# A change to a kernel

A Trainium2 kernel in raw Bass. Each change is traced through the code before it is run; then its result is given, and at the end why.

## The inputs

From the reference program:

~~~python
kernel_name = 'mk_gnn_ffn_d1_gnn_r8_44c1ef'
~~~

The reference program's inputs, by name, type and shape:

~~~text
x: float32 [6250, 256]
src: int32 [100000]
dst: int32 [100000]
edge_attr_64: float32 [100000, 64]
L0_gnn_W: float32 [256, 256]
L0_gnn_A: float32 [1, 576]
L0_ffn_Wr: float32 [256, 8]
L0_ffn_br: float32 [8]
L0_ffn_W1: float32 [8, 256, 256]
L0_ffn_b1: float32 [8, 256]
L0_ffn_g1: float32 [8, 256]
L0_ffn_be1: float32 [8, 256]
L0_ffn_m1: float32 [8, 256]
L0_ffn_v1: float32 [8, 256]
L0_ffn_W2: float32 [8, 256, 256]
L0_ffn_b2: float32 [8, 256]
L0_ffn_g2: float32 [8, 256]
L0_ffn_be2: float32 [8, 256]
L0_ffn_m2: float32 [8, 256]
L0_ffn_v2: float32 [8, 256]
L0_ffn_Wo: float32 [8, 256, 256]
L0_ffn_bo: float32 [8, 256]
~~~

## The kernel

This version passes the check below. Parts that the changes do not touch are left out, as marked.

~~~python
from contextlib import ExitStack
import concourse.bass as bass
from concourse import mybir
F32 = mybir.dt.float32
F32R = mybir.dt.float32r
BF16 = mybir.dt.bfloat16
I32 = mybir.dt.int32
U32 = mybir.dt.uint32
ALU = mybir.AluOpType
ACT = mybir.ActivationFunctionType
AX = mybir.AxisListType
NODES, EDGES, F, EDIM, EXPERTS = 6250, 100000, 256, 64, 8
NB = 125
NB_HALF = (NB + 1) // 2
BLOCKS = NODES // NB
GROUPS = BLOCKS // 2
TILES = 17
CAP = TILES * 128
ROW = F + 2
KC = F // 128
SPAN = 32
ROWS_D = EDGES // SPAN
PS = 125
CB = 5
CHUNKS = BLOCKS // CB
ALPHA, LN_EPS, BN_EPS = 0.2, 1e-5, 1e-3
FAR = 1e30
HI, LO = 0, 1
STAGED = 6
PRODUCTS = ((HI, HI), (HI, LO), (LO, HI))
NT_ROUNDS = [(0, 6), (6, 12), (12, 17)]
STEPS = {
    0: [("edges", 0)],
    1: [("nt0", 0)],
    2: [("scores", 0), ("nt1", 0)],
    3: [("nt2", 0), ("colmax", 0)],
    4: [("nodemax", 0)],
    5: [("spread", 0), ("edges", 1)],
    6: [("weights", 0), ("nt0", 1)],
    7: [("scores", 1), ("nt1", 1)],
    8: [("aggregate", 0), ("nt2", 1), ("colmax", 1)],
    9: [("nodemax", 1), ("turn", 0)],
    10: [("spread", 1), ("project", 0)],
    11: [("weights", 1)],
    13: [("aggregate", 1)],
    14: [("turn", 1)],
    15: [("project", 1)],
    16: [("moments", None)],
    17: [("normalise", None)],
    19: [("turn_x", None)],
    20: [("route", None)],
    21: [("gates", None)],
    22: [("turn_w", None)],
    23: [("base", None)],
}
SLOTS = 24
def layer_order():
    out = []
    for n in range(EXPERTS + 2):
        for layer, e in ((1, n), (2, n - 1), (3, n - 2)):
            if 0 <= e < EXPERTS:
                out.append((layer, e))
    return out
LAYERS = layer_order()
def gnn_ffn_program(nc, x, src, dst, edge_attr, gnn_W, gnn_A, Wr, br, W1, b1, g1, be1, m1, v1,
                    W2, b2, g2, be2, m2, v2, Wo, bo, out):
    table = nc.dram_tensor("table", (NODES, ROW), F32, kind="Internal").ap()
# ... lines 68 to 70 left out
    with ExitStack() as ctx:
        def sb(name, shape, dt=F32):
            return ctx.enter_context(nc.sbuf_tensor(name, shape, dt))
        def sem(name):
            return ctx.enter_context(nc.semaphore(name))
        def pair(name):
            return [sem(f"{name}{q}") for q in range(2)]
        def bank(name, dt=F32):
            return ctx.enter_context(nc.psum_tensor(name, [128, 2048 // (2 if dt == BF16 else 4)], dt))
# ... lines 80 to 89 left out
        ident = sb("ident", [128, 128])
# ... lines 91 to 105 left out
        std = sb("std", [NB, 2, CB])
# ... lines 107 to 121 left out
        XC, TR = 2 * CB * F, 2 * CB * ROW
# ... lines 123 to 125 left out
        t_edge = sb("t_edge", [128, 2, TILES])
        other = sb("other", [128, 2, NB, TILES], BF16)
        masked = sb("masked", [128, NB_HALF, TILES])
        colmax = sb("colmax", [128, NB])
# ... lines 130 to 132 left out
        spread = sb("spread", [128, TILES, 2])
        logit = sb("logit", [128, TILES])
        score = sb("score", [128, TILES])
        ex = sb("ex", [128, TILES])
        wgt = sb("wgt", [128, TILES, NB])
        den = sb("den", [NB, 2])
# ... lines 139 to 144 left out
        xn = sb("xn", [NB, 2, F])
# ... lines 146 to 149 left out
        r_inv = sb("r_inv", [NB, 2])
        r_w = sb("r_w", [NB, 2, EXPERTS])
        r_wT = aggT.rearrange("p c n -> p (c n)")[0:EXPERTS, :]
        gate = sb("gate", [NB, 2, EXPERTS])
        agg = base = xn
        h1 = sb("h1", [128, 2, 2, KC, 2 * NB], F32R)
        h2 = sb("h2", [128, 2, 2, KC, 2 * NB], F32R)
        h_mem = sb("h_mem", [128, 2, 512])
# ... lines 158 to 164 left out
        R = EXPERTS * KC
# ... lines 166 to 170 left out
        SAMPLES = EDGES // PS // SPAN
        HALF = BLOCKS * SAMPLES // 2
# ... lines 173 to 177 left out
        p_agg = bank("p_agg")
        p_nt = [bank("p_nt0", BF16), bank("p_nt1", BF16)]
        p_att = bank("p_att")
        p_mix = bank("p_mix")
# ... lines 182 to 218 left out
        other_ready = pair("other_ready")
        nt_done = sem("nt_done")
        mine_ready = sem("mine_ready")
        colmax_ready = sem("colmax_ready")
        colmax_turned = sem("colmax_turned")
        node_ready = sem("node_ready")
        spread_done = sem("spread_done")
        score_ready = sem("score_ready")
        exp_ready = sem("exp_ready")
        wgt_ready = sem("wgt_ready")
        agg_done = sem("agg_done")
        den_ready = sem("den_ready")
        agg_ready = sem("agg_ready")
        agg_turned = sem("agg_turned")
# ... lines 233 to 248 left out
        base_ready = sem("base_ready")
# ... lines 250 to 257 left out
        l3_done = sem("l3_done")
        y_added = sem("y_added")
        out_stored = sem("out_stored")
        def wait(eng, semaphore, value):
            if not isinstance(value, int) or value > 0:
                eng.wait_ge(semaphore, value)
        def over_groups(eng, attention, experts, last_expert=None):
            def group(i, attend, expert):
                for s in range(SLOTS):
                    if expert:
                        experts(i - 1, *LAYERS[s])
                    if attend:
                        for what, q in STEPS.get(s, []):
                            attention(i, what, q)
                if expert and last_expert:
                    last_expert(i - 1)
            group(0, True, False)
            with eng.Fori(1, GROUPS) as i:
                group(i, True, True)
            group(GROUPS, False, True)
        block = ctx.enter_context(nc.Block())
        @block.sync
        def _(sp):
            sp.dma_start(gw, gnn_W.rearrange("(c p) f -> p c f", p=128)).then_inc(l_gnn, 16)
            sp.dma_start(a_cols[:], gnn_A[0, 0:2 * F].rearrange("(c p) -> p c", p=128), allow_slow_non_contiguous=True).then_inc(l_gnn, 16)
            sp.dma_start(a_e[:], gnn_A[0:1, 2 * F:2 * F + EDIM].broadcast_to([128, EDIM])).then_inc(l_gnn, 16)
            sp.dma_start(xc[:, 0], x_blocks[:, 0:CB, :]).then_inc(l_x[0], 16)
            sp.dma_start(dst_all, dst.rearrange("(p n) -> p n", p=PS)).then_inc(l_dst, 16)
            sp.dma_start(xc[:, 1], x_blocks[:, CB:2 * CB, :]).then_inc(l_x[1], 16)
            for n, a in enumerate((b1, g1, be1, m1, v1, b2, g2, be2, m2, v2)):
                sp.dma_start(bn_in[:, n, :], a.rearrange("e (c p) -> (e c) p", p=128)).then_inc(l_bn, 16)
            sp.dma_start(wr[:], Wr.rearrange("(c p) e -> p c e", p=128)).then_inc(l_small, 16)
            sp.dma_start(br_row[:], br.rearrange("(o e) -> o e", o=1)).then_inc(l_small, 16)
            sp.dma_start(bo_sb[:], bo).then_inc(l_small, 16)
            def store_rows(c, q, last=False):
                sp.wait_ge(table_dots, c + 1)
                sp.dma_start(table_blocks[:, bass.ds(c * CB, CB), :], tr[:, q]).then_inc(table_stored[q], 16)
                if not last:
                    sp.dma_start(xc[:, q], x_blocks[:, bass.ds(c * CB + 2 * CB, CB), :]).then_inc(l_x[q], 16)
            sp.wait_ge(consts_ready, 1)
            with sp.Fori(0, CHUNKS // 2 - 1) as i:
                sp.wait_ge(w_split, i * STAGED)
                for n in range(STAGED):
                    w, k = (W1, W2, Wo)[n % 3], n // 3
                    sp.dma_start(w_staged[:, n], w[bass.ds(i * 2 + k, 1)].rearrange("e (c p) f -> p (e c) f", p=128)).then_inc(l_w, 16)
                for q in range(2):
                    store_rows(i * 2 + q, q)
            for q in range(2):
                store_rows(CHUNKS - 2 + q, q, last=True)
            sp.wait_ge(starts_ready, 1)
            def load_edges(i, q):
                first = sp.value_load(starts[0:1, bass.ds(i * 2 + q, 1)], min_val=0, max_val=EDGES - CAP)
                for t, of in ((src_t, src), (dst_t, dst)):
                    sp.dma_start(t[:, q, :], of[bass.ds(first, CAP)].rearrange("(p j) -> p j", j=TILES)).then_inc(edges_loaded[q], 16)
                sp.dma_start(attr[:, q], edge_attr[bass.ds(first, CAP), :].rearrange("(p j) d -> p j d", j=TILES)).then_inc(edges_loaded[q], 16)
            def load_x(i, q):
                sp.dma_start(x1[:, q, :], x[bass.ds(i * (2 * NB) + q * NB, NB), :]).then_inc(x_loaded[q], 16)
            def store_out(g):
                sp.wait_ge(y_added, g * EXPERTS + EXPERTS + 1)
                sp.dma_start(out[bass.ds(g * (2 * NB), 2 * NB), :].rearrange("(q p) f -> p q f", p=NB), acc[:]).then_inc(out_stored, 16)
            def next_loads(i):
                for q in range(2):
                    sp.wait_ge(gathered[q], i * (16 * TILES))
                    sp.wait_ge(other_ready[q], i)
                    load_edges(i, q)
                for q in range(2):
                    if q == 0:
                        sp.wait_ge(base_ready, i)
                    load_x(i, q)
            for q in range(2):
                load_edges(0, q)
                load_x(0, q)
            next_loads(1)
            with sp.Fori(2, GROUPS) as i:
                next_loads(i)
                store_out(i - 2)
            store_out(GROUPS - 2)
            store_out(GROUPS - 1)
            sp.wait_ge(out_stored, 16 * (GROUPS + 1))
        @block.gpsimd
        def _(pool):
            nc.gpsimd.memset(ones[:], 1.0)
            nc.gpsimd.memset(ident[:], 0.0)
            nc.gpsimd.memset(eps_ln[:], LN_EPS)
            nc.gpsimd.memset(eps_bn[:], BN_EPS)
            nc.gpsimd.memset(two_blocks[:], float(2 * NB))
            for q in range(2):
                nc.gpsimd.memset(block_base[:, q:q + 1], float(NB * q - 2 * NB))
            nc.gpsimd.iota(bound_row_i[:], pattern=[[NB, BLOCKS]], base=0, channel_multiplier=0)
            nc.gpsimd.iota(bound_col_i[:], pattern=[[0, 1]], base=0, channel_multiplier=NB)
            nc.gpsimd.iota(ids_i, pattern=[[1, NB], [0, TILES]], base=0, channel_multiplier=0)
            pool.drain()
            nc.gpsimd.affine_select(out=ident[:], in_=ident[:], compare_op=ALU.not_equal, fill=1.0, base=0,
                                    pattern=[[-1, 128]], channel_multiplier=1)
            nc.gpsimd.tensor_copy(bound_row[:], bound_row_i[:])
            nc.gpsimd.tensor_copy(bound_col[:], bound_col_i[:])
            nc.gpsimd.tensor_copy(node_ids.rearrange("p n j -> p (n j)"), ids_i)
            pool.drain()
            nc.gpsimd.tensor_copy(ident_b[:], ident[:]).then_inc(consts_ready, 1)
            def split_weights(i):
                for n in range(STAGED):
                    pool.wait_ge(l_w, i * (16 * STAGED) + 16 * STAGED)
                    w, k = (w1, w2, wo)[n % 3], n // 3
                    e = bass.ds(i * (2 * KC) + k * KC, KC)
                    nc.gpsimd.tensor_copy(w[:, HI, e], w_staged[:, n]).then_inc(w_hi_ready, 1)
                    pool.wait_ge(w_hi_ready, i * STAGED + n + 1)
                    nc.gpsimd.tensor_tensor(w[:, LO, e], w_staged[:, n], w[:, HI, e].bitcast(F32), ALU.subtract).then_inc(w_split, 1)
            pool.wait_ge(row_ready, 1)
            nc.gpsimd.indirect_dma_start(window, None, dst_rows, bass.IndirectOffsetOnAxis(ap=row_i[:].bitcast(U32), axis=0)).then_inc(window_loaded, 16)
            with pool.Fori(0, EXPERTS // 2) as i:
                split_weights(i)
            pool.wait_ge(w_split, 3 * EXPERTS)
            for q in range(2):
                pool.wait_ge(table_stored[q], 16 * (CHUNKS // 2))
            def gather(i, q):
                wait(pool, other_ready[q], i)
                pool.wait_ge(edges_loaded[q], i * 48 + 48)
                nc.gpsimd.tensor_tensor(block_base[:, q:q + 1], block_base[:, q:q + 1], two_blocks[:], ALU.add)
                wait(pool, agg_done, i * 2 + q - 1)
                nc.gpsimd.tensor_tensor(attr[:, q], attr[:, q], a_e[:].unsqueeze(1).broadcast_to([128, TILES, EDIM]),
                                        ALU.mult).then_inc(products_ready[q], 1)
                for j in range(TILES):
                    nc.gpsimd.indirect_dma_start(
                        rows[:, q, j, :], None, table,
                        bass.IndirectOffsetOnAxis(ap=src_t[:, q, j:j + 1].bitcast(U32), axis=0)).then_inc(gathered[q], 16)
            for q in range(2):
                gather(0, q)
            with pool.Fori(1, GROUPS) as i:
                for q in range(2):
                    gather(i, q)
        @block.scalar
        def _(act):
            act.nop().then_inc(h1_ready, 1)
            act.nop().then_inc(h2_ready, 1)
            act.nop().then_inc(out_stored, 16)
            act.wait_ge(consts_ready, 1)
            act.wait_ge(l_bn, 160)
# ... lines 395 to 397 left out
            def table_chunk(c, q):
                act.wait_ge(stats_ready, c + 1)
                nc.scalar.activation(std[:, q, :], mv[:, q, :, 1], ACT.Sqrt, bias=eps_ln[0:NB, :]).then_inc(std_ready, 1)
                act.wait_ge(rstd_ready, c + 1)
                wait(act, table_stored[q], (c - q) * 8)
                for b in range(CB):
                    last = nc.scalar.activation(tr[:, q, b, 0:F], xc[:, q, b, :], ACT.Identity,
                                                bias=nmr[:, q, b:b + 1], scale=rstd[:, q, b:b + 1])
                last.then_inc(table_rows, 1)
            for q in range(2):
                table_chunk(q, q)
            with act.Fori(1, CHUNKS // 2) as i:
                for q in range(2):
                    table_chunk(i * 2 + q, q)
            def attention(i, what, q):
                b = i * 2 + (q or 0)
                if what in ("nt0", "nt1", "nt2"):
                    r = int(what[2])
                    lo, hi = NT_ROUNDS[r]
                    act.wait_ge(nt_done, b * 3 + r + 1)
                    if r == 0:
                        wait(act, spread_done, b)
                    nc.scalar.activation(mine_T[:, lo:hi, :].rearrange("p j e -> p (j e)"),
                                         p_nt[(r) % 2][0:NB, 0:(hi - lo) * 128], ACT.Copy, bias=1.0, scale=-1.0).then_inc(mine_ready, 1)
                elif what == "weights":
                    act.wait_ge(score_ready, b + 1)
                    wait(act, wgt_ready, b)
                    nc.scalar.activation(ex[:], score[:], ACT.Exp).then_inc(exp_ready, 1)
                elif what == "aggregate":
                    act.wait_ge(den_ready, b + 1)
                    wait(act, agg_turned, b)
                    nc.scalar.activation(agg[:, q, :], p_agg[0:NB, 0:F], ACT.Copy, scale=den[:, 1:2]).then_inc(agg_ready, 1)
                elif what == "turn":
                    act.wait_ge(agg_turned, b + 1)
                    nc.scalar.activation(aggT.rearrange("p c n -> p (c n)"), p_mix[:, 0:KC * NB], ACT.Copy).then_inc(aggT_ready, 1)
                elif what == "moments":
                    act.wait_ge(moments_ready, i + 1)
                    nc.scalar.activation(lnstd[:], lnmv[:, :, 1], ACT.Sqrt, bias=eps_ln[0:NB, :]).then_inc(lnstd_ready, 1)
                elif what == "turn_x":
                    act.wait_ge(x_turned, i + 1)
                    nc.scalar.activation(xT[:, HI].rearrange("p c n -> p (c n)"), p_mix[:, 0:KC * 2 * NB], ACT.Copy).then_inc(xT_hi_ready, 1)
                elif what == "route":
                    act.wait_ge(negmax_ready, i + 1)
                    for z in range(2):
                        last = nc.scalar.activation(r_exp[:, z, :], p_mix[0:NB, z * EXPERTS:(z + 1) * EXPERTS], ACT.Exp,
                                                    bias=r_negmax[:, z:z + 1], accum_out=r_sum[:, z:z + 1])
                    last.then_inc(r_exp_ready, 1)
                elif what == "turn_w":
                    act.wait_ge(w_turned, i + 1)
                    nc.scalar.activation(r_wT, p_mix[0:EXPERTS, 0:2 * NB], ACT.Copy).then_inc(wT_ready, 1)
            def experts(g, layer, e):
                n = g * EXPERTS + e
                if layer == 3:
                    return
                done, bank_, h, full, hi_ready, lo_ready = ((l1_done, p_l1, h1, h1_full, h1_hi_ready, h1_ready),
                                                            (l2_done, p_l2, h2, h2_full, h2_hi_ready, h2_ready))[layer - 1]
                act.wait_ge(lo_ready, n + 1)
                act.wait_ge(done, n + 1)
                for m in range(KC):
                    k = e * KC + m
                    last = nc.scalar.activation(h_full[:, layer - 1, m, :], bank_[:, m * 2 * NB:(m + 1) * 2 * NB], ACT.Relu,
                                                bias=bn_cols[:, 2 * layer - 1, k:k + 1], scale=bn_cols[:, 2 * layer - 2, k:k + 1])
                last.then_inc(full, 1)
                act.wait_ge(full, n + 1)
                nc.scalar.activation(h[:, e % 2, HI], h_full[:, layer - 1], ACT.Copy).then_inc(hi_ready, 1)
            act.wait_ge(bn_cols_ready, 1)
            over_groups(act, attention, experts)
        @block.vector
        def _(v):
            V = nc.vector
            v.nop().then_inc(y_added, 1)
            V.memset(tr[:, :, :, F:F + 1], 1.0)
            v.wait_ge(l_gnn, 48)
            V.tensor_copy(a_wide, a_cols[:].unsqueeze(2).broadcast_to([128, 2 * KC, 128])).then_inc(awide_ready, 1)
            def stats(c, q):
                v.wait_ge(l_x[q], (c - q) * 8 + 16)
                for b in range(CB):
                    V.bn_stats(st6[:, q, b, :], xc[:, q, b, :])
                v.drain()
                for b in range(CB):
                    last = V.bn_aggr(mv[:, q, b, :], st6[:, q, b, :])
                last.then_inc(stats_ready, 1)
            def scale(c, q):
                v.wait_ge(std_ready, c + 1)
                V.reciprocal(rstd[:, q, :], std[:, q, :])
                v.drain()
                V.scalar_tensor_tensor(out=nmr[:, q, :], in0=mv[:, q, :, 0], scalar=-1.0, in1=rstd[:, q, :],
                                       op0=ALU.mult, op1=ALU.mult).then_inc(rstd_ready, 1)
            def dot_rows(c, q):
                v.wait_ge(table_rows, c + 1)
                for b in range(CB):
                    V.tensor_tensor_reduce(junk[:, 0, :], tr[:, q, b, 0:F], u_rows[:, 0, :], 1.0, 0.0, ALU.mult, ALU.add,
                                           dots[:, q, 0, b:b + 1])
                    V.tensor_tensor_reduce(junk[:, 1, :], tr[:, q, b, 0:F], u_rows[:, 1, :], 1.0, 0.0, ALU.mult, ALU.add,
                                           dots[:, q, 1, b:b + 1])
                    v.drain()
                V.tensor_copy(tr[:, q, :, F + 1], dots[:, q, 0, :]).then_inc(table_dots, 1)
                V.tensor_copy(sdst[:, bass.ds(c * CB, CB)], dots[:, q, 1, :])
# ... lines 496 to 500 left out
            v.drain()
            V.tensor_reduce(below_n[:], below, AX.X, ALU.add).then_inc(counts_ready, 1)
            v.wait_ge(gwT_done, 1)
            V.tensor_copy(gwT.rearrange("p c f -> p (c f)"), p_l1[:, :]).then_inc(gw_copied, 1)
# ... lines 505 to 518 left out
            v.drain()
            V.tensor_scalar(start_col[:], start_col[:], float(EDGES - CAP), None, ALU.min).then_inc(start_ready, 1)
            v.wait_ge(bn_var_ready, 1)
            V.reciprocal(bn_tmp, bn_tmp)
# ... lines 523 to 533 left out
            v.wait_ge(bn_turned, 1)
            V.tensor_copy(bn_cols.rearrange("p n k -> p (n k)"), p_l3[:, 0:4 * EXPERTS * KC]).then_inc(bn_cols_ready, 1)
            dot_rows(0, 0)
            with v.Fori(0, CHUNKS // 2 - 1) as i:
# ... lines 538 to 551 left out
            V.tensor_tensor(sdst_r[:], sdst_r[:], sdst3[:, :, 1], ALU.subtract)
            v.drain()
            V.tensor_copy(sdst3[:, :, 2], sdst_r[:])
            def attention(i, what, q):
                b = i * 2 + (q or 0)
                if what == "edges":
                    v.wait_ge(products_ready[q], i + 1)
                    V.tensor_scalar(dst_l[:], dst_t[:, q, :], block_base[:, q:q + 1], None, ALU.subtract)
                    V.tensor_reduce(s_edge[:], attr[:, q], AX.X, ALU.add)
                    v.drain()
                    wait(v, nt_done, (b - 1) * 3)
                    V.tensor_tensor(other[:, q], dst_l[:].unsqueeze(1).broadcast_to([128, NB, TILES]), node_ids[:],
                                    ALU.not_equal).then_inc(other_ready[q], 1)
                elif what == "scores":
                    v.wait_ge(other_ready[q], i + 1)
                    v.wait_ge(gathered[q], i * (16 * TILES) + 16 * TILES)
                    V.tensor_tensor(t_edge[:, q, :], rows[:, q, :, F + 1], s_edge[:], ALU.add)
                    v.drain()
                    for lo, hi in ((0, NB_HALF), (NB_HALF, NB)):
                        V.scalar_tensor_tensor(out=masked[:, 0:hi - lo], in0=other[:, q, lo:hi], scalar=-FAR,
                                               in1=t_edge[:, q, :].unsqueeze(1).broadcast_to([128, hi - lo, TILES]), op0=ALU.mult, op1=ALU.add)
                        v.drain()
                        last = V.tensor_reduce(colmax[:, lo:hi], masked[:, 0:hi - lo], AX.X, ALU.max)
                        if lo == 0:
                            v.drain()
                    last.then_inc(colmax_ready, 1)
                elif what == "nodemax":
                    v.wait_ge(colmax_turned, b + 1)
                    V.tensor_reduce(node_t[:, 0:1], p_att[0:NB, 0:128], AX.X, ALU.max)
                    V.tensor_copy(node6[:, 0:3], sdst3[:, bass.ds(b, 1), :].rearrange("p o k -> p (o k)"))
                    v.drain()
# ... lines 583 to 591 left out
                    V.tensor_copy(node6[:, 4:5], node_t[:, 3:4])
                    v.drain()
                    V.tensor_tensor(node6[:, 5:6], node_t[:, 3:4], node6[:, 4:5], ALU.subtract).then_inc(node_ready, 1)
                elif what == "spread":
                    v.wait_ge(spread_done, b + 1)
                    V.tensor_reduce(spread[:], p_att[:, 128:128 + 6 * TILES].rearrange("p (j v k) -> p j v k", v=2, k=3),
                                    AX.X, ALU.add)
                    v.drain()
                    V.tensor_tensor(logit[:], t_edge[:, q, :], spread[:, :, 0], ALU.add)
# ... lines 601 to 604 left out
                    v.drain()
                    V.tensor_scalar(score[:], logit[:], 0.0, None, ALU.min).then_inc(score_ready, 1)
                elif what == "weights":
                    v.wait_ge(exp_ready, b + 1)
                    wait(v, agg_done, b)
                    V.scalar_tensor_tensor(out=wgt[:], in0=other[:, q].rearrange("p n j -> p j n"), scalar=0.0,
                                           in1=ex[:].unsqueeze(2).broadcast_to([128, TILES, NB]),
                                           op0=ALU.is_equal, op1=ALU.mult).then_inc(wgt_ready, 1)
                elif what == "aggregate":
                    v.wait_ge(agg_done, b + 1)
                    V.tensor_scalar(den[:, 0:1], p_agg[0:NB, F:F + 1], 1e-30, None, ALU.max)
                    v.drain()
                    V.reciprocal(den[:, 1:2], den[:, 0:1]).then_inc(den_ready, 1)
                elif what == "project":
                    v.wait_ge(projected, b + 1)
                    v.wait_ge(x_loaded[q], i * 16 + 16)
                    V.tensor_tensor(x1[:, q, :], p_mix[0:NB, F:2 * F], x1[:, q, :], ALU.add).then_inc(x1_ready, 1)
                elif what == "moments":
                    v.drain()
                    for z in range(2):
# ... lines 625 to 629 left out
                elif what == "normalise":
                    v.wait_ge(lnstd_ready, i + 1)
                    wait(v, x_turned, i)
                    V.reciprocal(lnr[:], lnstd[:])
                    v.drain()
                    for z in range(2):
                        last = V.tensor_scalar(xn[:, z, :], x1[:, z, :], lnmv[:, z, 0:1], lnr[:, z:z + 1], ALU.subtract, ALU.mult)
                    last.then_inc(xn_ready, 1)
                elif what == "turn_x":
                    v.wait_ge(xT_hi_ready, i + 1)
                    V.tensor_tensor(xT[:, LO].rearrange("p c n -> p (c n)"), p_mix[:, 0:KC * 2 * NB],
                                    xT[:, HI].rearrange("p c n -> p (c n)").bitcast(F32), ALU.subtract).then_inc(xT_ready, 1)
                elif what == "route":
                    v.wait_ge(routed, i + 1)
                    V.tensor_reduce(r_negmax[:], p_mix[0:NB, 0:2 * EXPERTS].rearrange("p (q e) -> p q e", q=2), AX.X, ALU.max,
                                    negate=True).then_inc(negmax_ready, 1)
                elif what == "gates":
                    v.wait_ge(r_exp_ready, i + 1)
                    V.reciprocal(r_inv[:], r_sum[:])
# ... lines 649 to 651 left out
                    last.then_inc(r_w_ready, 1)
                elif what == "base":
                    v.wait_ge(bias_done, i + 1)
                    V.tensor_tensor(base[:], p_mix[0:NB, :].rearrange("p (q f) -> p q f", q=2), x1[:], ALU.add).then_inc(base_ready, 1)
            def add_layer(g, layer, e):
                n = g * EXPERTS + e
                if layer < 3:
                    h, hi_ready, ready = ((h1, h1_hi_ready, h1_ready), (h2, h2_hi_ready, h2_ready))[layer - 1]
                    v.wait_ge(hi_ready, n + 1)
                    V.tensor_tensor(h[:, e % 2, LO], h_full[:, layer - 1], h[:, e % 2, HI].bitcast(F32), ALU.subtract).then_inc(ready, 1)
                    return
                if e == 0:
                    V.tensor_copy(gate[:], r_w[:])
                    v.drain()
                    v.wait_ge(out_stored, g * 16 + 16)
                v.wait_ge(l3_done, n + 1)
                for z in range(2):
                    last = V.scalar_tensor_tensor(out=acc[:, z, :], in0=p_l3[0:NB, z * F:(z + 1) * F], scalar=gate[:, z, e:e + 1],
                                                  in1=(base if e == 0 else acc)[:, z, :], op0=ALU.mult, op1=ALU.add)
                last.then_inc(y_added, 1)
            def experts(g, layer, e):
                s = LAYERS.index((layer, e))
                if s > 0:
                    add_layer(g, *LAYERS[s - 1])
            def last_expert(g):
                add_layer(g, *LAYERS[-1])
            over_groups(v, attention, experts, last_expert)
        @block.tensor
        def _(pe):
            T = nc.tensor
# ... lines 682 to 694 left out
            pe.wait_ge(counts_ready, 1)
            T.matmul(p_att[0:BLOCKS, 0:1], below_n[:], ones[0:PS, 0:1], start=True, stop=True).then_inc(counts_summed, 1)
            pe.wait_ge(start_ready, 1)
            T.matmul(p_att[0:1, 64:64 + BLOCKS], start_col[:], ident[0:BLOCKS, 0:BLOCKS], start=True, stop=True).then_inc(start_turned, 1)
            pe.wait_ge(bn_rows_ready, 1)
            for n in range(4):
# ... lines 701 to 704 left out
            pe.wait_ge(bn_cols_ready, 1)
            pe.wait_ge(l_small, 48)
            def attention(i, what, q):
                b = i * 2 + (q or 0)
                if what in ("nt0", "nt1", "nt2"):
                    r = int(what[2])
                    lo, hi = NT_ROUNDS[r]
                    if r == 0:
                        pe.wait_ge(other_ready[q], i + 1)
                        wait(pe, mine_ready, b * 3)
                    if r == 2:
                        pe.wait_ge(mine_ready, b * 3 + 1)
# ... lines 717 to 719 left out
                elif what == "colmax":
                    pe.wait_ge(colmax_ready, b + 1)
                    wait(pe, score_ready, b)
                    T.transpose(p_att[0:NB, 0:128], colmax[:], ident[:]).then_inc(colmax_turned, 1)
                elif what == "spread":
                    pe.wait_ge(mine_ready, b * 3 + 3)
                    pe.wait_ge(node_ready, b + 1)
                    for j in range(TILES):
                        last = T.matmul(p_att[:, 128 + 6 * j:134 + 6 * j], mine_T[:, j, :], node6[:], start=True, stop=True)
                    last.then_inc(spread_done, 1)
                elif what == "aggregate":
                    pe.wait_ge(wgt_ready, b + 1)
                    wait(pe, agg_ready, b)
                    for j in range(TILES):
                        last = T.matmul(p_agg[0:NB, 0:F + 1], wgt[:, j, :], rows[:, q, j, 0:F + 1], start=(j == 0), stop=(j == TILES - 1))
                    last.then_inc(agg_done, 1)
                elif what == "turn":
                    pe.wait_ge(agg_ready, b + 1)
                    if q == 0:
                        wait(pe, base_ready, i)
                    else:
                        pe.wait_ge(x1_ready, b)
                    for c in range(KC):
                        last = T.transpose(p_mix[:, c * NB:(c + 1) * NB], agg[:, q, c * 128:(c + 1) * 128], ident[0:NB, 0:NB])
                    last.then_inc(agg_turned, 1)
                elif what == "project":
                    pe.wait_ge(aggT_ready, b + 1)
                    for c in range(KC):
# ... lines 748 to 767 left out
                elif what == "turn_w":
                    pe.wait_ge(r_w_ready, i + 1)
                    for z in range(2):
                        last = T.transpose(p_mix[0:EXPERTS, z * NB:(z + 1) * NB], r_w[:, z, :], ident[0:NB, 0:NB])
                    last.then_inc(w_turned, 1)
                elif what == "base":
                    pe.wait_ge(wT_ready, i + 1)
                    for z in range(2):
                        last = T.matmul(p_mix[0:NB, z * F:(z + 1) * F], r_wT[:, z * NB:(z + 1) * NB], bo_sb[:], start=True, stop=True)
                    last.then_inc(bias_done, 1)
            def experts(g, layer, e):
                n = g * EXPERTS + e
                if layer == 1:
                    if e == 0:
                        pe.wait_ge(xT_ready, g + 1)
                        pe.wait_ge(w_split, 3 * EXPERTS)
                    pe.wait_ge(h1_ready, n + 1)
                    for m in range(KC):
                        for c in range(KC):
                            for a, b in PRODUCTS:
                                last = T.matmul(p_l1[:, m * 2 * NB:(m + 1) * 2 * NB], w1[:, a, e * KC + c, m * 128:(m + 1) * 128], xT[:, b, c, :],
                                                start=(c == 0 and (a, b) == PRODUCTS[0]), stop=(c == KC - 1 and (a, b) == PRODUCTS[-1]))
                    last.then_inc(l1_done, 1)
                elif layer == 2:
                    pe.wait_ge(h2_ready, n + 1)
                    pe.wait_ge(h1_ready, n + 2)
                    for m in range(KC):
                        for c in range(KC):
                            for a, b in PRODUCTS:
                                last = T.matmul(p_l2[:, m * 2 * NB:(m + 1) * 2 * NB], w2[:, a, e * KC + c, m * 128:(m + 1) * 128], h1[:, e % 2, b, c, :],
                                                start=(c == 0 and (a, b) == PRODUCTS[0]), stop=(c == KC - 1 and (a, b) == PRODUCTS[-1]))
                    last.then_inc(l2_done, 1)
                else:
                    pe.wait_ge(y_added, n + 1)
                    pe.wait_ge(h2_ready, n + 2)
                    for z in range(2):
                        for c in range(KC):
                            for a, b in PRODUCTS:
                                last = T.matmul(p_l3[0:NB, z * F:(z + 1) * F], h2[:, e % 2, a, c, z * NB:(z + 1) * NB], wo[:, b, e * KC + c, :],
                                                start=(c == 0 and (a, b) == PRODUCTS[0]), stop=(c == KC - 1 and (a, b) == PRODUCTS[-1]))
                    last.then_inc(l3_done, 1)
            over_groups(pe, attention, experts)
_INS = ['x', 'src', 'dst', 'edge_attr_64', 'L0_gnn_W', 'L0_gnn_A', 'L0_ffn_Wr', 'L0_ffn_br', 'L0_ffn_W1', 'L0_ffn_b1',
        'L0_ffn_g1', 'L0_ffn_be1', 'L0_ffn_m1', 'L0_ffn_v1', 'L0_ffn_W2', 'L0_ffn_b2', 'L0_ffn_g2', 'L0_ffn_be2',
        'L0_ffn_m2', 'L0_ffn_v2', 'L0_ffn_Wo', 'L0_ffn_bo']
def kernel(**inputs):
# ... lines 814 to 818 left out
    for name in _INS:
        a = _np.ascontiguousarray(inputs[name])
        arrays[f"in_{name}_dram"] = a
        args.append(nc.dram_tensor(f"in_{name}_dram", a.shape, mybir.dt.from_np(a.dtype), kind="ExternalInput").ap())
    out = nc.dram_tensor("out_dram", (NODES, F), F32, kind="ExternalOutput").ap()
# ... lines 824 to 827 left out
~~~

## The check

Each version is built for the chip and then run in the instruction-level simulator with its race detector on. The run must end, and the outputs must be finite and agree with the reference within bounds. A version can fail by a data race, a semaphore race, a deadlock, NaN or inf, wrong values, a read of memory that it has not written, or a refusal by the build. The simulator fills memory that was never written with NaN and refuses most reads of bytes that still belong to an earlier tile. The race detector takes semaphore waits and drains, with what follows from them, as order. Queue order serves between TensorE's matmuls and transposes, except in the row-tile case below; on another engine it does not order a compute instruction's write after an earlier compute instruction's read, whatever the distance. It also counts as data races, when nothing orders them, two engines on one PSUM bank and 32-partition quadrant, reads included; two matmuls from different row tiles of one tiling mode into one bank and quadrant; and two Pool instructions in which different Q7 cores both read or both write the same 16 partitions, the cores being counted from each operand's start partition. A wait on an engine's compute instruction covers its earlier compute instructions. Most reads of SBUF or PSUM bytes last written under another tensor's name are refused, padding included.

## Change 1, to the kernel above

~~~diff
--- before.py
+++ after.py
@@ -29,39 +29,31 @@
 STAGED = 6
 PRODUCTS = ((HI, HI), (HI, LO), (LO, HI))
 NT_ROUNDS = [(0, 6), (6, 12), (12, 17)]
-STEPS = {
-    0: [("edges", 0)],
-    1: [("nt0", 0)],
-    2: [("scores", 0), ("nt1", 0)],
-    3: [("nt2", 0), ("colmax", 0)],
-    4: [("nodemax", 0)],
-    5: [("spread", 0), ("edges", 1)],
-    6: [("weights", 0), ("nt0", 1)],
-    7: [("scores", 1), ("nt1", 1)],
-    8: [("aggregate", 0), ("nt2", 1), ("colmax", 1)],
-    9: [("nodemax", 1), ("turn", 0)],
-    10: [("spread", 1), ("project", 0)],
-    11: [("weights", 1)],
-    13: [("aggregate", 1)],
-    14: [("turn", 1)],
-    15: [("project", 1)],
-    16: [("moments", None)],
-    17: [("normalise", None)],
-    19: [("turn_x", None)],
-    20: [("route", None)],
-    21: [("gates", None)],
-    22: [("turn_w", None)],
-    23: [("base", None)],
+SLOTS = 24
+FRAMES = 3
+BLOCK_STEPS = {
+    "edges": 0, "nt0": 1, "scores0": 1, "nt1": 1, "nt2": 2, "scores1": 2, "colmax": 4, "nodemax": 5, "spread": 6,
+    "score": 7, "exp": 7, "weights": 8, "aggregate0": 10, "aggregate1": 11, "aggregate2": 12, "den": 13, "scale": 13,
+    "turn": 14, "turned": 14, "project": 15, "residual": 16,
 }
-SLOTS = 24
-def layer_order():
-    out = []
-    for n in range(EXPERTS + 2):
-        for layer, e in ((1, n), (2, n - 1), (3, n - 2)):
-            if 0 <= e < EXPERTS:
-                out.append((layer, e))
-    return out
-LAYERS = layer_order()
+GROUP_STEPS = {
+    "moments": 28, "std": 28, "normalise": 29, "turn_x": 30, "x_hi": 30, "x_lo": 31, "route": 32, "route_max": 33,
+    "route_exp": 33, "gates": 34, "turn_w": 35, "turned_w": 35, "bias": 36, "base": 37,
+}
+AGG_PARTS = [(0, 6), (6, 12), (12, 17)]
+FIRST_LAYER = {1: 32, 2: 36, 3: 40}
+def timetable():
+    steps, layers = {}, {}
+    for name, slot in BLOCK_STEPS.items():
+        for q in range(2):
+            steps.setdefault(slot + q * (SLOTS // 2), []).append((name, q))
+    for name, slot in GROUP_STEPS.items():
+        steps.setdefault(slot, []).append((name, 0))
+    for layer, slot in FIRST_LAYER.items():
+        for e in range(EXPERTS):
+            layers[slot + 3 * e] = (layer, e)
+    return steps, layers
+STEPS, LAYERS = timetable()
 def gnn_ffn_program(nc, x, src, dst, edge_attr, gnn_W, gnn_A, Wr, br, W1, b1, g1, be1, m1, v1,
                     W2, b2, g2, be2, m2, v2, Wo, bo, out):
     table = nc.dram_tensor("table", (NODES, ROW), F32, kind="Internal").ap()
@@ -151,7 +143,8 @@
         r_w = sb("r_w", [NB, 2, EXPERTS])
         r_wT = aggT.rearrange("p c n -> p (c n)")[0:EXPERTS, :]
         gate = sb("gate", [NB, 2, EXPERTS])
-        agg = base = xn
+        base = xn
+        agg = wgt.rearrange("p j n -> p (j n)")[0:NB, 0:F]
         h1 = sb("h1", [128, 2, 2, KC, 2 * NB], F32R)
         h2 = sb("h2", [128, 2, 2, KC, 2 * NB], F32R)
         h_mem = sb("h_mem", [128, 2, 512])
@@ -219,6 +212,7 @@
         other_ready = pair("other_ready")
         nt_done = sem("nt_done")
         mine_ready = sem("mine_ready")
+        half_ready = sem("half_ready")
         colmax_ready = sem("colmax_ready")
         colmax_turned = sem("colmax_turned")
         node_ready = sem("node_ready")
@@ -261,20 +255,21 @@
         def wait(eng, semaphore, value):
             if not isinstance(value, int) or value > 0:
                 eng.wait_ge(semaphore, value)
-        def over_groups(eng, attention, experts, last_expert=None):
-            def group(i, attend, expert):
+        def over_groups(eng, attention, experts, behind=0):
+            def frame(i, ages):
                 for s in range(SLOTS):
-                    if expert:
-                        experts(i - 1, *LAYERS[s])
-                    if attend:
-                        for what, q in STEPS.get(s, []):
-                            attention(i, what, q)
-                if expert and last_expert:
-                    last_expert(i - 1)
-            group(0, True, False)
-            with eng.Fori(1, GROUPS) as i:
-                group(i, True, True)
-            group(GROUPS, False, True)
+                    for age in ages:
+                        if s + age * SLOTS - behind in LAYERS:
+                            experts(i - age, *LAYERS[s + age * SLOTS - behind])
+                    for age in ages:
+                        for what, q in STEPS.get(s + age * SLOTS, []):
+                            attention(i - age, what, q)
+            frame(0, (0,))
+            frame(1, (1, 0))
+            with eng.Fori(FRAMES - 1, GROUPS) as i:
+                frame(i, (2, 1, 0))
+            frame(GROUPS, (2, 1))
+            frame(GROUPS + 1, (2,))
         block = ctx.enter_context(nc.Block())
         @block.sync
         def _(sp):
@@ -315,24 +310,28 @@
             def store_out(g):
                 sp.wait_ge(y_added, g * EXPERTS + EXPERTS + 1)
                 sp.dma_start(out[bass.ds(g * (2 * NB), 2 * NB), :].rearrange("(q p) f -> p q f", p=NB), acc[:]).then_inc(out_stored, 16)
-            def next_loads(i):
+            def next_edges(i):
                 for q in range(2):
                     sp.wait_ge(gathered[q], i * (16 * TILES))
                     sp.wait_ge(other_ready[q], i)
                     load_edges(i, q)
+            def next_x(i):
+                sp.wait_ge(base_ready, i)
                 for q in range(2):
-                    if q == 0:
-                        sp.wait_ge(base_ready, i)
                     load_x(i, q)
             for q in range(2):
                 load_edges(0, q)
                 load_x(0, q)
-            next_loads(1)
-            with sp.Fori(2, GROUPS) as i:
-                next_loads(i)
+            next_edges(1)
+            next_edges(2)
+            next_x(1)
+            with sp.Fori(2, GROUPS - 1) as i:
+                next_edges(i + 1)
+                next_x(i)
                 store_out(i - 2)
-            store_out(GROUPS - 2)
-            store_out(GROUPS - 1)
+            next_x(GROUPS - 1)
+            for g in range(GROUPS - 3, GROUPS):
+                store_out(g)
             sp.wait_ge(out_stored, 16 * (GROUPS + 1))
         @block.gpsimd
         def _(pool):
@@ -410,7 +409,7 @@
                 for q in range(2):
                     table_chunk(i * 2 + q, q)
             def attention(i, what, q):
-                b = i * 2 + (q or 0)
+                b = i * 2 + q
                 if what in ("nt0", "nt1", "nt2"):
                     r = int(what[2])
                     lo, hi = NT_ROUNDS[r]
@@ -419,30 +418,30 @@
                         wait(act, spread_done, b)
                     nc.scalar.activation(mine_T[:, lo:hi, :].rearrange("p j e -> p (j e)"),
                                          p_nt[(r) % 2][0:NB, 0:(hi - lo) * 128], ACT.Copy, bias=1.0, scale=-1.0).then_inc(mine_ready, 1)
-                elif what == "weights":
+                elif what == "exp":
                     act.wait_ge(score_ready, b + 1)
                     wait(act, wgt_ready, b)
                     nc.scalar.activation(ex[:], score[:], ACT.Exp).then_inc(exp_ready, 1)
-                elif what == "aggregate":
+                elif what == "scale":
                     act.wait_ge(den_ready, b + 1)
                     wait(act, agg_turned, b)
-                    nc.scalar.activation(agg[:, q, :], p_agg[0:NB, 0:F], ACT.Copy, scale=den[:, 1:2]).then_inc(agg_ready, 1)
-                elif what == "turn":
+                    nc.scalar.activation(agg, p_agg[0:NB, 0:F], ACT.Copy, scale=den[:, 1:2]).then_inc(agg_ready, 1)
+                elif what == "turned":
                     act.wait_ge(agg_turned, b + 1)
                     nc.scalar.activation(aggT.rearrange("p c n -> p (c n)"), p_mix[:, 0:KC * NB], ACT.Copy).then_inc(aggT_ready, 1)
-                elif what == "moments":
+                elif what == "std":
                     act.wait_ge(moments_ready, i + 1)
                     nc.scalar.activation(lnstd[:], lnmv[:, :, 1], ACT.Sqrt, bias=eps_ln[0:NB, :]).then_inc(lnstd_ready, 1)
-                elif what == "turn_x":
+                elif what == "x_hi":
                     act.wait_ge(x_turned, i + 1)
                     nc.scalar.activation(xT[:, HI].rearrange("p c n -> p (c n)"), p_mix[:, 0:KC * 2 * NB], ACT.Copy).then_inc(xT_hi_ready, 1)
-                elif what == "route":
+                elif what == "route_exp":
                     act.wait_ge(negmax_ready, i + 1)
                     for z in range(2):
                         last = nc.scalar.activation(r_exp[:, z, :], p_mix[0:NB, z * EXPERTS:(z + 1) * EXPERTS], ACT.Exp,
                                                     bias=r_negmax[:, z:z + 1], accum_out=r_sum[:, z:z + 1])
                     last.then_inc(r_exp_ready, 1)
-                elif what == "turn_w":
+                elif what == "turned_w":
                     act.wait_ge(w_turned, i + 1)
                     nc.scalar.activation(r_wT, p_mix[0:EXPERTS, 0:2 * NB], ACT.Copy).then_inc(wT_ready, 1)
             def experts(g, layer, e):
@@ -552,8 +551,13 @@
             V.tensor_tensor(sdst_r[:], sdst_r[:], sdst3[:, :, 1], ALU.subtract)
             v.drain()
             V.tensor_copy(sdst3[:, :, 2], sdst_r[:])
+            def greatest(q, lo, hi):
+                V.scalar_tensor_tensor(out=masked[:, 0:hi - lo], in0=other[:, q, lo:hi], scalar=-FAR,
+                                       in1=t_edge[:, q, :].unsqueeze(1).broadcast_to([128, hi - lo, TILES]), op0=ALU.mult, op1=ALU.add)
+                v.drain()
+                return V.tensor_reduce(colmax[:, lo:hi], masked[:, 0:hi - lo], AX.X, ALU.max)
             def attention(i, what, q):
-                b = i * 2 + (q or 0)
+                b = i * 2 + q
                 if what == "edges":
                     v.wait_ge(products_ready[q], i + 1)
                     V.tensor_scalar(dst_l[:], dst_t[:, q, :], block_base[:, q:q + 1], None, ALU.subtract)
@@ -562,19 +566,15 @@
                     wait(v, nt_done, (b - 1) * 3)
                     V.tensor_tensor(other[:, q], dst_l[:].unsqueeze(1).broadcast_to([128, NB, TILES]), node_ids[:],
                                     ALU.not_equal).then_inc(other_ready[q], 1)
-                elif what == "scores":
+                elif what == "scores0":
                     v.wait_ge(other_ready[q], i + 1)
                     v.wait_ge(gathered[q], i * (16 * TILES) + 16 * TILES)
                     V.tensor_tensor(t_edge[:, q, :], rows[:, q, :, F + 1], s_edge[:], ALU.add)
                     v.drain()
-                    for lo, hi in ((0, NB_HALF), (NB_HALF, NB)):
-                        V.scalar_tensor_tensor(out=masked[:, 0:hi - lo], in0=other[:, q, lo:hi], scalar=-FAR,
-                                               in1=t_edge[:, q, :].unsqueeze(1).broadcast_to([128, hi - lo, TILES]), op0=ALU.mult, op1=ALU.add)
-                        v.drain()
-                        last = V.tensor_reduce(colmax[:, lo:hi], masked[:, 0:hi - lo], AX.X, ALU.max)
-                        if lo == 0:
-                            v.drain()
-                    last.then_inc(colmax_ready, 1)
+                    greatest(q, 0, NB_HALF).then_inc(half_ready, 1)
+                elif what == "scores1":
+                    v.wait_ge(half_ready, b + 1)
+                    greatest(q, NB_HALF, NB).then_inc(colmax_ready, 1)
                 elif what == "nodemax":
                     v.wait_ge(colmax_turned, b + 1)
                     V.tensor_reduce(node_t[:, 0:1], p_att[0:NB, 0:128], AX.X, ALU.max)
@@ -592,7 +592,7 @@
                     V.tensor_copy(node6[:, 4:5], node_t[:, 3:4])
                     v.drain()
                     V.tensor_tensor(node6[:, 5:6], node_t[:, 3:4], node6[:, 4:5], ALU.subtract).then_inc(node_ready, 1)
-                elif what == "spread":
+                elif what == "score":
                     v.wait_ge(spread_done, b + 1)
                     V.tensor_reduce(spread[:], p_att[:, 128:128 + 6 * TILES].rearrange("p (j v k) -> p j v k", v=2, k=3),
                                     AX.X, ALU.add)
@@ -606,16 +606,16 @@
                     V.tensor_scalar(score[:], logit[:], 0.0, None, ALU.min).then_inc(score_ready, 1)
                 elif what == "weights":
                     v.wait_ge(exp_ready, b + 1)
-                    wait(v, agg_done, b)
+                    wait(v, agg_turned, b)
                     V.scalar_tensor_tensor(out=wgt[:], in0=other[:, q].rearrange("p n j -> p j n"), scalar=0.0,
                                            in1=ex[:].unsqueeze(2).broadcast_to([128, TILES, NB]),
                                            op0=ALU.is_equal, op1=ALU.mult).then_inc(wgt_ready, 1)
-                elif what == "aggregate":
+                elif what == "den":
                     v.wait_ge(agg_done, b + 1)
                     V.tensor_scalar(den[:, 0:1], p_agg[0:NB, F:F + 1], 1e-30, None, ALU.max)
                     v.drain()
                     V.reciprocal(den[:, 1:2], den[:, 0:1]).then_inc(den_ready, 1)
-                elif what == "project":
+                elif what == "residual":
                     v.wait_ge(projected, b + 1)
                     v.wait_ge(x_loaded[q], i * 16 + 16)
                     V.tensor_tensor(x1[:, q, :], p_mix[0:NB, F:2 * F], x1[:, q, :], ALU.add).then_inc(x1_ready, 1)
@@ -635,11 +635,11 @@
                     for z in range(2):
                         last = V.tensor_scalar(xn[:, z, :], x1[:, z, :], lnmv[:, z, 0:1], lnr[:, z:z + 1], ALU.subtract, ALU.mult)
                     last.then_inc(xn_ready, 1)
-                elif what == "turn_x":
+                elif what == "x_lo":
                     v.wait_ge(xT_hi_ready, i + 1)
                     V.tensor_tensor(xT[:, LO].rearrange("p c n -> p (c n)"), p_mix[:, 0:KC * 2 * NB],
                                     xT[:, HI].rearrange("p c n -> p (c n)").bitcast(F32), ALU.subtract).then_inc(xT_ready, 1)
-                elif what == "route":
+                elif what == "route_max":
                     v.wait_ge(routed, i + 1)
                     V.tensor_reduce(r_negmax[:], p_mix[0:NB, 0:2 * EXPERTS].rearrange("p (q e) -> p q e", q=2), AX.X, ALU.max,
                                     negate=True).then_inc(negmax_ready, 1)
@@ -653,7 +653,7 @@
                 elif what == "base":
                     v.wait_ge(bias_done, i + 1)
                     V.tensor_tensor(base[:], p_mix[0:NB, :].rearrange("p (q f) -> p q f", q=2), x1[:], ALU.add).then_inc(base_ready, 1)
-            def add_layer(g, layer, e):
+            def experts(g, layer, e):
                 n = g * EXPERTS + e
                 if layer < 3:
                     h, hi_ready, ready = ((h1, h1_hi_ready, h1_ready), (h2, h2_hi_ready, h2_ready))[layer - 1]
@@ -661,21 +661,15 @@
                     V.tensor_tensor(h[:, e % 2, LO], h_full[:, layer - 1], h[:, e % 2, HI].bitcast(F32), ALU.subtract).then_inc(ready, 1)
                     return
                 if e == 0:
+                    v.wait_ge(out_stored, g * 16 + 16)
                     V.tensor_copy(gate[:], r_w[:])
                     v.drain()
-                    v.wait_ge(out_stored, g * 16 + 16)
                 v.wait_ge(l3_done, n + 1)
                 for z in range(2):
                     last = V.scalar_tensor_tensor(out=acc[:, z, :], in0=p_l3[0:NB, z * F:(z + 1) * F], scalar=gate[:, z, e:e + 1],
                                                   in1=(base if e == 0 else acc)[:, z, :], op0=ALU.mult, op1=ALU.add)
                 last.then_inc(y_added, 1)
-            def experts(g, layer, e):
-                s = LAYERS.index((layer, e))
-                if s > 0:
-                    add_layer(g, *LAYERS[s - 1])
-            def last_expert(g):
-                add_layer(g, *LAYERS[-1])
-            over_groups(v, attention, experts, last_expert)
+            over_groups(v, attention, experts, behind=1)
         @block.tensor
         def _(pe):
             T = nc.tensor
@@ -705,7 +699,7 @@
             pe.wait_ge(bn_cols_ready, 1)
             pe.wait_ge(l_small, 48)
             def attention(i, what, q):
-                b = i * 2 + (q or 0)
+                b = i * 2 + q
                 if what in ("nt0", "nt1", "nt2"):
                     r = int(what[2])
                     lo, hi = NT_ROUNDS[r]
@@ -727,12 +721,13 @@
                     for j in range(TILES):
                         last = T.matmul(p_att[:, 128 + 6 * j:134 + 6 * j], mine_T[:, j, :], node6[:], start=True, stop=True)
                     last.then_inc(spread_done, 1)
-                elif what == "aggregate":
-                    pe.wait_ge(wgt_ready, b + 1)
-                    wait(pe, agg_ready, b)
-                    for j in range(TILES):
+                elif what.startswith("aggregate"):
+                    if what == "aggregate0":
+                        pe.wait_ge(wgt_ready, b + 1)
+                    for j in range(*AGG_PARTS[int(what[-1])]):
                         last = T.matmul(p_agg[0:NB, 0:F + 1], wgt[:, j, :], rows[:, q, j, 0:F + 1], start=(j == 0), stop=(j == TILES - 1))
-                    last.then_inc(agg_done, 1)
+                    if what == "aggregate2":
+                        last.then_inc(agg_done, 1)
                 elif what == "turn":
                     pe.wait_ge(agg_ready, b + 1)
                     if q == 0:
@@ -740,7 +735,7 @@
                     else:
                         pe.wait_ge(x1_ready, b)
                     for c in range(KC):
-                        last = T.transpose(p_mix[:, c * NB:(c + 1) * NB], agg[:, q, c * 128:(c + 1) * 128], ident[0:NB, 0:NB])
+                        last = T.transpose(p_mix[:, c * NB:(c + 1) * NB], agg[:, c * 128:(c + 1) * 128], ident[0:NB, 0:NB])
                     last.then_inc(agg_turned, 1)
                 elif what == "project":
                     pe.wait_ge(aggT_ready, b + 1)
@@ -770,7 +765,7 @@
                     for z in range(2):
                         last = T.transpose(p_mix[0:EXPERTS, z * NB:(z + 1) * NB], r_w[:, z, :], ident[0:NB, 0:NB])
                     last.then_inc(w_turned, 1)
-                elif what == "base":
+                elif what == "bias":
                     pe.wait_ge(wT_ready, i + 1)
                     for z in range(2):
                         last = T.matmul(p_mix[0:NB, z * F:(z + 1) * F], r_wT[:, z * NB:(z + 1) * NB], bo_sb[:], start=True, stop=True)
~~~

### Trace

1. The hunks, in order.
 - STEPS and LAYERS become a timetable: block steps at slots 0 to 16 plus 12q, group steps 28 to 37, layers at 32/36/40 + 3e.
 - `agg` moves from `xn` to the first 256 words of each partition of `wgt`; `base` stays on `xn`.
 - Semaphore `half_ready` is new.
 - `over_groups` runs frames with ages 2, 1, 0, and vector experts run one slot behind.
 - Sync splits loads into `next_edges` and `next_x`, with edges one group further ahead.
 - Scalar steps are renamed; `scale` writes the new `agg`.
 - Vector: scores split in halves; `weights` waits `agg_turned` instead of `agg_done`; the `out_stored` wait moves before the `gate` copy.
 - Tensor: aggregate split into parts 0-6, 6-12, 12-17, and `wait(pe, agg_ready, b)` removed; `turn` reads the new `agg`.

2. Coverage of frames. Frame 0 runs group 0 at slots 0-23, frame 1 groups 0 and 1, the loop frames 2-24, frame 25 groups 23 and 24, frame 26 group 24. The last layer slot is 40+21 = 61, on vector 62, below 72. Layer slots are 2, 0 and 1 mod 3, so none overwrites another in the dictionary. Every group gets all 24 layer entries and every step once.

3. Does `agg` overwrite `wgt` while TensorE still reads it? `scale` waits `den_ready, b + 1`; `den` waited `agg_done, b + 1`, incremented by aggregate2's last matmul. All 17 tiles have been read by then. The next writer, `weights` of b+1, has `wait(v, agg_turned, b)` with its own b, so the transposes of the preceding block are finished. For b = 0 the integer wait falls away and no `agg` exists yet. Shape: 17*125 = 2125 words per partition, slice 125 x 256, F32, read under the same tensor name and after the ACT write through `agg_ready`.

4. Removed `agg_ready` wait: can aggregate0 of b write `p_agg` while ACT reads block b-1? TensorE issues turn(b-1) at slot 14 and aggregate0(b) at 22, relative to b-1. That turn waits `agg_ready, b + 1` with its own b, which is the removed condition. The vector read of `p_agg` precedes `den_ready`, which precedes `agg_ready`. `den` itself is rewritten only after the next `agg_done`, behind the same turn. Bank closed.

5. The split accumulation. Between parts TensorE writes other banks (`p_mix`, `p_l1`, `p_l2`). By the Trainium skill's PSUM page, a first matmul clears bits only in its own bank and quadrants, so the open group in `p_agg` keeps its bits. `start` is only at j = 0 and `stop` only at j = 16. Parts 1 and 2 need no fresh wait, since aggregate0 waited `wgt_ready`.

6. Split scores: is `masked` overwritten while the first reduce reads it? The first `tensor_reduce` increments `half_ready`, and scores1 waits b+1 before writing. For block b+1, scores0 has a drain before `greatest`. `colmax` is rewritten at relative slot 13; nodemax at slot 5 already waited `colmax_turned`. `half_ready` has one producer and one ordered waiter.

7. Overlap of neighbouring blocks: edges(b+1) at 12 rewrites `s_edge` and `dst_l`, last read at slots 0 and 1, with drains between. `other[:, q]` of b-2 is guarded by `nt_done >= (b-1)*3` and, on vector itself, by drains after its `weights`. `mine_T` is guarded by `spread_done, b`; `node6` by the `spread_done` wait in score; `ex` by `wgt_ready`; `score` by `exp_ready`.

8. `p_mix` order modulo 24 for a frame: turn(i-1,1) at 2, project 3, residual 4, turn_x 6, x_lo 7, route 8, turn_w 11, bias 12, base 13, then turn(i,0) at 14 and project 15. This is the old cyclic order. turn q=0 waits `base_ready, i`; q=1 waits `x1_ready, b`. Lines 748-767 are left out, so route's and turn_x's own waits are unseen, but the order they guard is unchanged. `r_wT` on `aggT` is read by bias at 12, and `aggT` is rewritten after the turn at 14.

9. `xT` is the tight one. Layer 1, e = 7, of group g-1 is at 53, frame g+1 slot 5. turn_x of group g is at 30, the same frame's slot 6. ACT writes `xT[:, HI]` after `x_turned`, an increment behind that expert's matmuls; the skill's TensorE page has matmuls complete in program order. Vector writes LO after HI. Closed by one slot.

10. Experts now run across group boundaries: group period 24 = 8*3, so L1(n), L2(n-1), L3(n-2) continues unbroken. Parity e%2 stays consistent since 8 is even. `h1[e%2]` is rewritten after `l1_done, n + 1`, behind L2(n-2); `h2` after `l2_done`, behind L3(n-2).

11. `gate`: the last read for group g-1 is at slot 62, phase 14; the copy for g is at phase 17. The moved wait `out_stored, g*16+16` follows the store, which waited all `y_added` of g-1, so the reads are finished. `base` written at 37 is read at 41 behind the drain after the copy. In the last frames `r_w` reaches the copy through `bias_done`. `xn` is rewritten at the next frame's slot 5, after base's read.

12. Sync against deadlock. In frame i the loop turn does `next_edges(i+1)`, needing edges(i,1) at slot 12 and gather(i,1), which needs `agg_done` 2i, at slot 0. Then `next_x(i)` needs base(i-1) at slot 13; residual wants x at 16. Then `store_out(i-2)` needs slot 14; vector wants it at 17. First trips: next_edges(2) needs frame 1 slot 12, next_x(1) frame 1 slot 13, before 16. Last: next_x(24), then store 22 before frame 24 slot 17; store 23 needs frame 25 slot 14 before slot 17, value 400. Final value 16*26 matches 25 stores plus the nop.

13. Same-slot waits between engines: exp(7) on score(7) on spread(6); scale(13) on den(13) on aggregate2(12); turn(14) on scale(13); route_exp(33) on route_max(33) on route(32). L2(e) at 36+3e needs vector L1(e) at 33+3e; L3(e) at 40+3e needs vector L2(e) at 37+3e. Every edge points to an earlier slot or forward within one; no cycle appears. At slot 28 residual(1) is inserted before moments.

14. `rows[:, q]` reuse: gather(i,q) waits `agg_done` 2i+q-1, covering block b-2. `edges_loaded`, `gathered` and `x_loaded` each have their next increments behind the current waiters, through the loads, `agg_done` and `base_ready`. No space grows apart from one semaphore.

15. Weighing: nothing found stays open. The riskiest new access is ACT writing `agg` into `wgt`, closed by `act.wait_ge(den_ready, b + 1)` on one side and `wait(v, agg_turned, b)` on the other. The remaining doubt is in the left-out waits and the one-slot margin at `xT`. The forecast is a pass.

Verdict before the run: it passes the check (chance of passing: 87 in 100).

### Result

The version passed the check.

## Why change 1 passed

A near version failed with a data race:

~~~text
RaceCondition: Single-core race (core 0)
WRITE(gate) without proper synchronization with prior op READ(gate) which is DVE instruction #2737, but this WRITE is only synchronized with DVE instructions through #2735.
Prior Instruction I-2045 : DVE TensorScalarPtr wait:S[l3_done]>=192 out=[dt.float32@acc_set:[[512, 125], [1, 256]]] in=[dt.float32@p_l3_set:[[512, 125], [1, 256]], dt.float32@gate_set+7:[[16, 125], [1, 1]], dt.float32@acc_set:[[512, 125], [1, 256]]] op0=AluOpType.mult reverse0=False op1=AluOpType.add reverse1=False apply_transpose=False is_tensor_scalar_addr=False is_scalar_tensor_tensor=True is_tensor_tensor_scan=False negate_second_output=False 
[cut]
~~~

From that version to this one:

~~~diff
--- before.py
+++ after.py
@@ -607,5 +607,5 @@
                 elif what == "weights":
                     v.wait_ge(exp_ready, b + 1)
-                    wait(v, agg_done, b)
+                    wait(v, agg_turned, b)
                     V.scalar_tensor_tensor(out=wgt[:], in0=other[:, q].rearrange("p n j -> p j n"), scalar=0.0,
                                            in1=ex[:].unsqueeze(2).broadcast_to([128, TILES, NB]),
@@ -662,7 +662,7 @@
                     return
                 if e == 0:
+                    v.wait_ge(out_stored, g * 16 + 16)
                     V.tensor_copy(gate[:], r_w[:])
                     v.drain()
-                    v.wait_ge(out_stored, g * 16 + 16)
                 v.wait_ge(l3_done, n + 1)
                 for z in range(2):
~~~

The tight place is `gate`. On the vector queue, group 23's last layer-3 update runs at slot 62, frame 25 slot 14. Group 24's `V.tensor_copy(gate[:], r_w[:])` runs three slots later, at frame 25 slot 17. Frame 25 is `frame(GROUPS, (2, 1))`, so it lacks the age-0 steps, whose `scores1` drain falls between those two points in full frames.

The near version copied before its wait on `out_stored`. Its message names the pair's older read: `gate_set+7` after `l3_done>=192`, which is expert 7 of group 23. The deciding rule comes from the check: outside TensorE, queue order does not order a write after an earlier read.

Here `v.wait_ge(out_stored, g * 16 + 16)` stands first. For g = 24 it needs 400, so store 23 must be complete. That store waited `y_added` for 193, which the last of those reads increments.

In the kernel before the change, the late copy was likely ordered through `h1_ready`: ACT waited for a vector increment made after the read, and vector then waited for ACT's `h1_hi_ready`.

The other differing line, `wait(v, agg_turned, b)`, states at `weights` that the transposes of `agg` have ended, which the wait on `projected` in the preceding block's `residual` already implied. The message does not show a race on `agg`.

On a chip. No chip run of this version is shown, and a pass in the simulator leaves that open.

The trace in hindsight. The forecast was right. Step 11 decided it: reads of `gate` at phase 14, copy at phase 17, and the moved wait behind a store that waited for every `y_added` of the earlier group. Step 3 closed the other line that differs from the near version. Step 15 ranked the `agg` write as riskiest, while the run shows the `gate` line at work. Step 8 rested on left-out lines 748-767 for the waits of `route` and `turn_x`; the pass settles that doubt and the one-slot margin at `xT` for the simulator only.

To carry over. When a software pipeline is re-timed, check each same-engine overwrite after a read outside TensorE in the last, partly filled frames, where drains from the newest group's steps are absent, and find a covering wait or an explicit drain placed before the write.
